# A change to a kernel

A Trainium2 kernel in raw Bass. Each change is traced through the code before it is run; then its result is given, and at the end why.

## The inputs

From the reference program:

~~~python
kernel_name = 'mk_gnn_ffn_d2_gnn_r32_6ed72a'
~~~

The reference program's inputs, by name, type and shape:

~~~text
x: float32 [3125, 256]
src: int32 [50000]
dst: int32 [50000]
edge_attr_3: float32 [50000, 3]
edge_type_64: int32 [50000]
L0_gnn_query_emb: float32 [256]
L0_gnn_Wq: float32 [256, 256]
L0_gnn_bq: float32 [256]
L0_gnn_Wk: float32 [256, 256]
L0_gnn_bk: float32 [256]
L0_gnn_Wv: float32 [256, 256]
L0_gnn_bv: float32 [256]
L0_gnn_rel_w: float32 [64, 64]
L0_gnn_Wo: float32 [256, 256]
L0_gnn_bo: float32 [256]
L0_gnn_gamma: float32 [256]
L0_gnn_beta: float32 [256]
L0_ffn_attention_mask: float32 [8, 1, 1, 128]
L0_ffn_wr: float32 [256, 1]
L0_ffn_br: float32 [1]
L0_ffn_w1: float32 [256, 1024]
L0_ffn_b1: float32 [1024]
L0_ffn_w2: float32 [1024, 256]
L0_ffn_b2: float32 [256]
L1_gnn_lin_src_w0: float32 [64, 64]
L1_gnn_lin_src_w1: float32 [64, 64]
L1_gnn_lin_dst_w0: float32 [64, 64]
L1_gnn_lin_dst_w1: float32 [64, 64]
L1_gnn_tp1_w00: float32 [64, 64]
L1_gnn_tp1_w11: float32 [64, 64]
L1_gnn_tp1_w01: float32 [64, 64]
L1_gnn_tp1_w10: float32 [64, 64]
L1_gnn_tp2_w00: float32 [64, 64]
L1_gnn_tp2_w11: float32 [64, 64]
L1_gnn_tp2_w01: float32 [64, 64]
L1_gnn_tp2_w10: float32 [64, 64]
L1_gnn_lin_hidden_w0: float32 [64, 64]
L1_gnn_lin_hidden_w1: float32 [64, 64]
L1_gnn_lin_scalar_w: float32 [64, 64]
L1_ffn_Wr: float32 [256, 8]
L1_ffn_W1s: float32 [256, 1024]
L1_ffn_b1s: float32 [1024]
L1_ffn_W2s: float32 [1024, 256]
L1_ffn_b2s: float32 [256]
L1_ffn_W1p: float32 [8, 256, 1024]
L1_ffn_b1p: float32 [8, 1024]
L1_ffn_W2p: float32 [8, 1024, 256]
L1_ffn_b2p: float32 [8, 256]
~~~

## The kernel

This version passes the check below. Parts that the changes do not touch are left out, as marked.

~~~python
from contextlib import ExitStack
import numpy as np
import concourse.bass as bass
from concourse import mybir
ALU = mybir.AluOpType
ACT = mybir.ActivationFunctionType
F32 = mybir.dt.float32
BF16 = mybir.dt.bfloat16
I32 = mybir.dt.int32
U32 = mybir.dt.uint32
AX = mybir.AxisListType
ENGINE = mybir.EngineType
ds = bass.ds
N = 3125
E = 50000
D = 256
P = 125
NT = N // P
G = 5
NG = NT // G
H, HD = 4, 64
# ... lines 22 to 25 left out
STEPS = T // U
ER_T = -(-E // (EP * U)) * U
TX = T + 8 * U
REC = 8
R_SRC, R_LO, R_TYPE, R_VEC, R_DST = 0, 1, 2, 3, 6
BIG = 1.0e30
FF = 1024
NF = FF // 128
NE = 8
KEPT = max(1, N // 2) - 1
EPS = 1e-5
# ... lines 37 to 41 left out
CT = 128 // H
# ... lines 43 to 47 left out
SPLIT = (0, 320, G * P)
# ... lines 49 to 51 left out
        self.nc, self.ctx = nc, ctx
# ... lines 53 to 59 left out
class Chain:
    def __init__(self, eng, sem):
        self.eng, self.sem, self.n = eng, sem, 0
    def __call__(self, ins):
        self.n += 1
        ins.then_inc(self.sem, 1)
        self.eng.wait_ge(self.sem, self.n)
# ... lines 67 to 71 left out
        sem = Sems(nc, ctx)
# ... lines 73 to 76 left out
        block = ctx.enter_context(nc.Block())
# ... lines 78 to 91 left out
        def _(dve):
            ch = Chain(dve, s_cast)
            dve.wait_ge(s_made, 7)
            ch(dve.tensor_copy(m.iota[:, :], iota_i[:, :]))
            ch(dve.tensor_copy(m.part[:, :], part_i[:, :]))
@stage
def build_sort(nc, m, a, x_room, rows, vec, half):
    FULL, REST = E // EP, E % EP
    NE_T = ER_T
    ST = NE_T // U
    NB = 4
    BT = NE_T // NB
    PART = 14
    NH = NT + 1
    RR, RP, RK = 4, 4, 3
    STATS, NORM, QKV = 0, 14, 20
    with ExitStack() as ctx:
        sem = Sems(nc, ctx)
        def sb(name, shape, dt=F32):
            return ctx.enter_context(nc.sbuf_tensor(f"o_{name}", shape, dt))
        def ps(name, parts=128):
            return ctx.enter_context(nc.psum_tensor(f"o_{name}", [parts, 512], F32))
# ... lines 114 to 117 left out
        hi = sb("hi", [EP, NE_T])
        lo = sb("lo", [EP, NE_T])
# ... lines 120 to 123 left out
        turned = sb("turned", [BT, NB, EP])
# ... lines 125 to 136 left out
        row = [sb(f"row{r}", [EP, U * EP]) for r in range(RR)]
        row_lo = [sb(f"row_lo{r}", [EP, U * EP], BF16) for r in range(RR)]
        lo_hot_t = [sb(f"lo_hot_t{b}", [EP, U, EP]) for b in range(2)]
        junk = sb("junk", [EP, U, EP], BF16)
# ... lines 141 to 155 left out
        h_t = [sb(f"h_t{b}", [128, 2, P]) for b in range(2)]
        kv = [sb(f"kv{r}", [P, 2 * D]) for r in range(RK)]
        qf = [sb(f"qf{b}", [P, D]) for b in range(2)]
        ps_t, ps_vk, ps_q, ps_cnt = ps("ps_t"), ps("ps_vk"), ps("ps_q"), ps("ps_cnt")
        ps_base = [ps(f"ps_base{b}") for b in range(2)]
        s_dst, s_src, s_type, s_vec, s_x = [sem("o_" + n) for n in ("dst", "src", "type", "vec", "x")]
        s_w = sem("o_w")
# ... lines 163 to 175 left out
        s_sum = sem("o_sum")
        s_nt = sem("o_nt")
        s_row = [sem(f"o_row{r}") for r in range(RR)]
# ... lines 179 to 189 left out
        s_sq = sem("o_sq")
        s_norm = sem("o_norm")
# ... lines 192 to 196 left out
        s_tr = sem("o_tr")
        s_ht = sem("o_ht")
# ... lines 199 to 204 left out
        block = ctx.enter_context(nc.Block())
# ... lines 206 to 527 left out
            def normalise(j):
                dve.tensor_scalar(m.h[:, j, :], m.x[:, j, :], mean[:, j, 0:1], rstd[:, j:j + 1],
                                  ALU.subtract, ALU.mult).then_inc(s_norm, 1)
# ... lines 531 to 585 left out
        sem = Sems(nc, ctx)
        s_rec = [sem(f"s_recl{i}") for i in range(4)]
        s_src = sem("s_src")
        block = ctx.enter_context(nc.Block())
        cut = [0, TX // 4, TX // 2, 3 * TX // 4, TX]
        view = m.rec_d.rearrange("(t p) c -> p t c", p=EP)
        @block.sync
        def _(sp):
            for i in range(0, 4, 2):
                sp.dma_start(m.rec[:, cut[i]:cut[i + 1], :], view[:, cut[i]:cut[i + 1], :]).then_inc(s_rec[i], 16)
        @block.scalar
        def _(act):
            for i in range(1, 4, 2):
                act.dma_start(m.rec[:, cut[i]:cut[i + 1], :], view[:, cut[i]:cut[i + 1], :]).then_inc(s_rec[i], 16)
        @block.vector
        def _(dve):
            for i in range(4):
                dve.wait_ge(s_rec[i], 16)
            dve.tensor_copy(m.src[:, :], m.rec[:, :, R_SRC]).then_inc(s_src, 1)
# ... lines 605 to 607 left out
        sem = Sems(nc, ctx)
        s_ch = sem("s_vec")
        s_sq = sem("s_sq")
        sq = ctx.enter_context(nc.sbuf_tensor("vsq", [EP, TX, 3], F32))
        n2 = ctx.enter_context(nc.sbuf_tensor("vn2", [EP, TX], F32))
        block = ctx.enter_context(nc.Block())
        @block.scalar
        def _(act):
            act.wait_ge(s_ch, 2)
            act.activation(n2[:, :], n2[:, :], ACT.Sqrt).then_inc(s_sq, 1)
        @block.vector
        def _(dve):
            ch = Chain(dve, s_ch)
            vec = m.rec[:, :, R_VEC:R_VEC + 3]
            ch(dve.tensor_tensor(sq[:, :, :], vec, vec, ALU.mult))
            ch(dve.tensor_reduce(n2[:, :], sq[:, :, :], AX.X, ALU.add))
            dve.wait_ge(s_sq, 1)
            ch(dve.tensor_scalar(n2[:, :], n2[:, :], 1e-12, None, ALU.add))
            ch(dve.reciprocal(n2[:, :], n2[:, :]))
            ch(dve.tensor_tensor(m.unit[:, :, :], vec, n2[:, :, None].to_broadcast([EP, TX, 3]), ALU.mult))
            ch(dve.tensor_tensor(sq[:, :, :], m.unit[:, :, :], m.unit[:, :, :], ALU.mult))
            ch(dve.tensor_reduce(m.unit2[:, :], sq[:, :, :], AX.X, ALU.add))
@stage
def layer_norm(nc, m, tag, x, y, gamma=None, beta=None):
    with ExitStack() as ctx:
        sem = Sems(nc, ctx)
        st = ctx.enter_context(nc.sbuf_tensor(f"st_{tag}", [P, NT, 6], F32))
        mv = ctx.enter_context(nc.sbuf_tensor(f"mv_{tag}", [P, NT, 2], F32))
        rs = ctx.enter_context(nc.sbuf_tensor(f"rs_{tag}", [P, NT], F32))
        s_st = sem(f"s_st_{tag}")
        s_sq = sem(f"s_sq_{tag}")
        s_ch = sem(f"s_ch_{tag}")
        block = ctx.enter_context(nc.Block())
# ... lines 641 to 664 left out
        def _(act):
            act.wait_ge(s_ch, 5)
            act.activation(rs[:, :], rs[:, :], ACT.Sqrt).then_inc(s_sq, 1)
@stage
def add_all(nc, tag, pairs):
    with ExitStack() as ctx:
        s_ch = Sems(nc, ctx)(f"s_add_{tag}")
        block = ctx.enter_context(nc.Block())
        @block.vector
        def _(dve):
            ch = Chain(dve, s_ch)
            for out, x, y in pairs:
                ch(dve.tensor_tensor(out, x, y, ALU.add))
@stage
def project(nc, m, tag, prepare, weights, width, finish, keep=None, halves=2, own=0, slot0=None, between=None,
            on_sync=None):
    NW = len(weights)
    with ExitStack() as ctx:
        sem = Sems(nc, ctx)
# ... lines 684 to 686 left out
        ps_t = ctx.enter_context(nc.psum_tensor(f"ps_t_{tag}", [128, 6, 256], F32))
        ps_o = ctx.enter_context(nc.psum_tensor(f"ps_o_{tag}", [128, 6, 256], F32))
        s_prep = sem(f"s_prep_{tag}")
        s_tr = sem(f"s_tr_{tag}")
# ... lines 691 to 693 left out
        s_own = sem(f"s_own_{tag}")
        block = ctx.enter_context(nc.Block())
        if on_sync is not None:
            @block.sync
            def _(sp):
                def finished(g):
                    sp.wait_ge(s_fin, NW * g + 2 * NW + 1)
                on_sync(sp, sem, finished)
# ... lines 702 to 709 left out
            def ch(ins):
                count[0] += 1
                ins.then_inc(s_own, 1)
                dve.wait_ge(s_own, base[0] + count[0])
# ... lines 714 to 764 left out
        def _(act):
            def body(g, b):
                act.wait_ge(s_tr, g + 3)
                act.wait_ge(s_fin, NW * g + 1)
                view = ps_t[:, 0:G, :].rearrange("p u (k n) -> p u k n", k=2)[:, :, 0:halves, 0:P]
                if keep is not None:
                    for k in range(halves):
                        act.activation(keep(g, k), view[:, :, k, :], ACT.Copy)
                act.activation(rows_t[b][:, :, 0:halves, :], view, ACT.Copy).then_inc(s_evac, 1)
            groups(act, body)
            body(NG - 1, (NG - 1) % 2)
# ... lines 776 to 782 left out
def build_links(nc, m):
    W = NC * 128
    with ExitStack() as ctx:
        sem = Sems(nc, ctx)
        def sb(name, shape, dt=F32):
            return ctx.enter_context(nc.sbuf_tensor(f"k_{name}", shape, dt))
# ... lines 789 to 791 left out
        last = sb("last", [EP, H])
        turned = sb("turned", [STEPS, 2 * U * EP], BF16)
# ... lines 794 to 800 left out
        s_ch = sem("k_ch")
        s_pe = sem("k_pe")
        s_act = sem("k_act")
        s_out = sem("k_out")
        block = ctx.enter_context(nc.Block())
        marks = {}
        @block.vector
        def _(dve):
# ... lines 809 to 820 left out
            row = dt.rearrange("p c e -> p (c e)")
# ... lines 822 to 859 left out
        def _(act):
            act.wait_ge(s_pe, 1)
            act.activation(turned[:, :], ps_r[:, :], ACT.Copy).then_inc(s_act, 1)
            act.wait_ge(s_ch, marks["cut"])
            act.activation(m.cut[:, :], m.cut[:, :], ACT.Copy, scale=-BIG).then_inc(s_act, 1)
        @block.sync
        def _(sp):
            sp.wait_ge(s_act, 1)
            sp.dma_start(m.rows_d[:, :], turned[:, :]).then_inc(s_out, 16)
            sp.wait_ge(s_out, 16)
@stage
def build_attention(nc, m, room):
    W = U * EP
    HW = HD + 1
    R = 3
    with ExitStack() as ctx:
        sem = Sems(nc, ctx)
        used = [0]
        def sb(name, shape, dt=F32):
            return ctx.enter_context(nc.sbuf_tensor(f"a_{name}", shape, dt))
        def part(n):
# ... lines 881 to 890 left out
        turned, top = part(128), part(128)
        ends = part(2 * H).rearrange("p (c h) -> p c h", c=2)
        mine = part(2 * CT).rearrange("p (c t) -> p c t", c=2)
# ... lines 894 to 902 left out
        ps_q = [ctx.enter_context(nc.psum_tensor(f"a_psq{b}", [EP, U, D], F32)) for b in range(2)]
# ... lines 904 to 908 left out
        s_row = [sem(f"a_row{r}") for r in range(R)]
        s_kv = [sem(f"a_kv{r}") for r in range(R)]
        s_go = sem("a_go")
        s_ht = sem("a_ht")
# ... lines 913 to 916 left out
        s_sum = sem("a_sum")
# ... lines 918 to 923 left out
        s_ch = sem("a_ch")
        s_w = sem("a_w")
        s_fac = sem("a_fac")
        block = ctx.enter_context(nc.Block())
# ... lines 928 to 954 left out
        def _(sp):
            for s in range(STEPS):
                if s >= R:
                    sp.wait_ge(s_ht, s - R + 1)
                sp.dma_start(rowb[s % R][:, :], m.rows_d[s:s + 1, :].to_broadcast([128, 2 * W])
                             ).then_inc(s_row[s % R], 16)
# ... lines 961 to 985 left out
        def _(pe):
            def queries(s):
                b = s % 2
                pe.wait_ge(s_ht, s + 1)
                tiles = node_tiles(s, ENGINE.PE)
# ... lines 991 to 1058 left out
        def _(dve):
# ... lines 1060 to 1108 left out
            def scans(c, left, right):
                at = c * 128
# ... lines 1111 to 1121 left out
            def across(c):
                at = c * CT
# ... lines 1124 to 1163 left out
            tiles = None
            for now in range(STEPS + LAG + 2):
# ... lines 1166 to 1179 left out
                if 0 <= v < STEPS:
                    tiles = node_tiles(v, ENGINE.DVE)
# ... lines 1182 to 1198 left out
def build_geometric(nc, m):
    MW = D
    R = 4
    AHEAD = 2
    with ExitStack() as ctx:
        sem = Sems(nc, ctx)
        def sb(name, shape, dt=F32):
            return ctx.enter_context(nc.sbuf_tensor(name, shape, dt))
# ... lines 1207 to 1216 left out
        vec = [sb(f"g_vec{b}", [EP, U, 192]) for b in range(2)]
# ... lines 1218 to 1220 left out
        ps_t = ctx.enter_context(nc.psum_tensor("g_pst", [128, U, EP], F32))
        ps_h = ctx.enter_context(nc.psum_tensor("g_psh", [64, U, EP], F32))
# ... lines 1223 to 1227 left out
        s_y = sem("g_y")
        s_tr = sem("g_tr")
        s_ut = sem("g_ut")
        s_h = sem("g_h")
# ... lines 1232 to 1243 left out
        s_sum = sem("g_sum")
        block = ctx.enter_context(nc.Block())
# ... lines 1246 to 1258 left out
        def _(act):
            def turned(s, b):
                act.wait_ge(s_tr, s + 1)
                act.activation(ut[b][:, :, :], ps_t[:, :, :], ACT.Copy).then_inc(s_ut, 1)
# ... lines 1263 to 1265 left out
            def exps(s, b):
# ... lines 1267 to 1270 left out
                for u in range(U):
                    act.activation(ex[b][:, u, :], ps_o[b][:, u, 192:256], ACT.Exp, bias=nm[b][:, u:u + 1],
                                   accum_out=z[b][:, u:u + 1])
# ... lines 1274 to 1295 left out
        def _(pe):
            def turn(s, r):
                pe.wait_ge(s_y, s + 1)
                for u in range(U):
                    last = pe.transpose(ps_t[:, u, :], rows[r][:, u, 0:128], m.ident[:, :])
                last.then_inc(s_tr, 1)
# ... lines 1302 to 1340 left out
        def _(dve):
# ... lines 1342 to 1363 left out
            def step(s, r):
                b = r % 2
                last = s == STEPS
                tiles = node_tiles_of(nc, m, s - 1, ENGINE.DVE) if s else None
# ... lines 1368 to 1416 left out
def build_geometric_weights(nc, m, a):
# ... lines 1418 to 1423 left out
    with ExitStack() as ctx:
        sem = Sems(nc, ctx)
        w = ctx.enter_context(nc.sbuf_tensor("gw_w", [64, 12, 64], F32))
        wt = ctx.enter_context(nc.sbuf_tensor("gw_wt", [64, 6, 64], F32))
# ... lines 1428 to 1431 left out
        ps = [ctx.enter_context(nc.psum_tensor(f"gw_ps{i}", [64, 8, 64], F32)) for i in range(3)]
        s_in = sem("gw_in")
        s_tr = sem("gw_tr")
# ... lines 1435 to 1437 left out
        block = ctx.enter_context(nc.Block())
        LS0, LS1, T00, T11, T01, T10, U00, U11, U01, U10, LH0, LH1 = range(12)
        @block.sync
        def _(sp):
            for i, n in enumerate(names):
                sp.dma_start(w[:, i, :], a["L1_gnn_" + n]).then_inc(s_in, 16)
            sp.wait_ge(s_ev, 7)
            sp.dma_start(m.w_h[64:128, :], up[:, 0, :]).then_inc(s_mv, 16)
            sp.dma_start(m.w_o[64:128, 0:192], up[:, 1:4, :].rearrange("p c d -> p (c d)")).then_inc(s_mv, 16)
            sp.dma_start(m.w_d[64:128, 0, 64:128], m.w_d[0:64, 0, 0:64]).then_inc(s_mv, 16)
            sp.dma_start(m.w_l[64:128, :], up[:, 4, :]).then_inc(s_mv, 16)
            sp.wait_ge(s_mv, 64)
        @block.tensor
        def _(pe):
            i64 = m.ident[0:64, 0:64]
            pe.wait_ge(s_in, 16 * 12)
            for k, i in enumerate((LS0, LS1, T00, T11, T01, T10)):
                last = pe.transpose(ps[0][:, k, :], w[:, i, :], i64)
            last.then_inc(s_tr, 1)
# ... lines 1457 to 1459 left out
            last.then_inc(s_tr, 1)
# ... lines 1461 to 1465 left out
            last.then_inc(s_tr, 1)
# ... lines 1467 to 1475 left out
            last.then_inc(s_tr, 1)
        @block.vector
        def _(dve):
            dve.wait_ge(s_tr, 1)
            dve.tensor_copy(wt[:, :, :], ps[0][:, 0:6, :]).then_inc(s_ev, 1)
            dve.wait_ge(s_tr, 2)
            dve.tensor_copy(pr[:, :, :], ps[1][:, 0:4, :]).then_inc(s_ev, 1)
            dve.wait_ge(s_tr, 3)
            dve.tensor_scalar(abt[:, :, :], ps[2][:, 0:4, :], kap, None, ALU.mult).then_inc(s_ev, 1)
            dve.tensor_scalar(ab[:, :, :], ps[2][:, 4:6, :], kap, None, ALU.mult).then_inc(s_ev, 1)
            dve.memset(m.w_d[:, :, :], 0.0).then_inc(s_z, 1)
            dve.wait_ge(s_tr, 4)
# ... lines 1488 to 1494 left out
            dve.tensor_scalar(up[:, 3, :], ps[1][:, 4, :], sq3 * ctp, None, ALU.mult).then_inc(s_ev, 1)
# ... lines 1496 to 1501 left out
            dve.tensor_scalar(m.w_d[0:64, 1, 128:192], ps[1][:, 5, :], ctp, None, ALU.mult).then_inc(s_ev, 1)
@stage
def feed_forward(nc, m, tag, act_func, net, gate=None, later=None, rows=False, room=None):
    with ExitStack() as ctx:
        sem = Sems(nc, ctx)
        def sb(name, shape, dt=F32):
            return ctx.enter_context(nc.sbuf_tensor(f"{name}_{tag}", shape, dt))
        w1 = sb("w1", [128, 2, FF])
        w2 = sb("w2", [128, NF, D])
        b1 = sb("b1", [128, NF])
        b2 = sb("b2", [P, D])
        hs = sb("hs", [128, NF, G * P]) if room is None else room
        t = sb("t", [P, G, D]) if gate is not None else None
        ps_h = [ctx.enter_context(nc.psum_tensor(f"ps_h{b}_{tag}", [128, 1024], F32)) for b in range(2)]
        ps_y = ctx.enter_context(nc.psum_tensor(f"ps_y_{tag}", [128, 6, 256], F32))
        s_w = sem(f"s_w_{tag}")
        s_h = sem(f"s_h_{tag}")
        s_g = sem(f"s_g_{tag}")
        s_y = sem(f"s_y_{tag}")
        s_t = sem(f"s_t_{tag}")
        s_ch = sem(f"s_ch_{tag}")
# ... lines 1523 to 1525 left out
        block = ctx.enter_context(nc.Block())
        @block.sync
        def _(sp):
            with nc.allow_non_contiguous_dma(reason="biases down the partitions, 4 KB each"):
                sp.dma_start(w1[:, :, :], net[0].rearrange("(k p) f -> p k f", p=128)).then_inc(s_w, 16)
                sp.dma_start(b1[:, :], net[1].rearrange("(c p) -> p c", p=128)).then_inc(s_w, 16)
                sp.dma_start(w2[:, :, :], net[2].rearrange("(c p) d -> p c d", p=128)).then_inc(s_w, 16)
                sp.dma_start(b2[:, :], net[3].rearrange("(o d) -> o d", o=1).to_broadcast([P, D])).then_inc(s_w, 16)
# ... lines 1534 to 1542 left out
            def _(pool):
                on_pool(pool)
        @block.tensor
        def _(pe):
            pe.sem_inc(s_g, 2)
            pe.wait_ge(s_w, 64)
            with pe.Fori(0, NG) as n:
                for c in range(NF):
                    pe.wait_ge(s_g, n * NF + c + 1)
# ... lines 1552 to 1557 left out
                    last.then_inc(s_h, 1)
                pe.wait_ge(s_t, n + 1)
                pe.wait_ge(s_g, n * NF + NF + 2)
# ... lines 1561 to 1564 left out
                last.then_inc(s_y, 1)
        @block.scalar
        def _(act):
            act.sem_inc(s_y, 1)
            act.wait_ge(s_w, 64)
            with act.Fori(0, NG) as n:
                act.wait_ge(s_y, n + 1)
                for c in range(NF):
                    act.wait_ge(s_h, n * NF + c + 1)
                    for i in range(2):
                        last = act.activation(hs[:, c, SPLIT[i]:SPLIT[i + 1]],
                                              ps_h[c % 2][:, 512 * i:512 * i + SPLIT[i + 1] - SPLIT[i]],
                                              act_func, bias=b1[:, c:c + 1])
                    last.then_inc(s_g, 1)
        @block.vector
        def _(dve):
            dve.sem_inc(s_t, 1)
            dve.wait_ge(s_w, 64)
            with dve.Fori(0, NG) as n:
                x = m.x[:, ds(n * G, G), :]
                bias = b2[:, None, :].to_broadcast([P, G, D])
                if gate is None:
                    dve.tensor_tensor(x, x, bias, ALU.add).then_inc(s_ch, 1)
                    dve.wait_ge(s_ch, 2 * n + 1)
                    dve.wait_ge(s_y, n + 2)
                    dve.tensor_tensor(x, x, ps_y[0:P, 0:G, :], ALU.add).then_inc(s_t, 1)
                    dve.wait_ge(s_t, n + 2)
                    dve.sem_inc(s_ch, 1)
                else:
                    dve.wait_ge(s_y, n + 2)
                    dve.tensor_tensor(t[:, :, :], ps_y[0:P, 0:G, :], bias, ALU.add).then_inc(s_t, 1)
                    dve.wait_ge(s_t, n + 2)
                    dve.tensor_tensor(t[:, :, :], t[:, :, :], gate(n).to_broadcast([P, G, D]), ALU.mult
                                      ).then_inc(s_ch, 1)
                    dve.wait_ge(s_ch, 2 * n + 1)
# ... lines 1600 to 1657 stand in the diff
        sem = Sems(nc, ctx)
        def sb(name, shape, dt=F32):
            return ctx.enter_context(nc.sbuf_tensor(f"r_{name}", shape, dt))
        mx = sb("mx", [P, NT])
        p = sb("p", [P, NT, NE])
        sm = sb("sm", [P, NT])
        cmp_ = sb("cmp", [P, NT, NE])
        rank = sb("rank", [P, NT, NE])
        sel = sb("sel", [P, NT, NE])
        tot = sb("tot", [P, NT, NE])
        upto = sb("upto", [P, NT, NE])
        cnt = sb("cnt", [P, NE])
        cnt_i = sb("cnt_i", [P, 2, NE], I32)
        end = sb("end", [P, NE])
        place = sb("place", [P, NT, NE])
        passed = sb("passed", [1, ETX, NE])
        of_tile = sb("of_tile", [1, ETX])
        ps = ctx.enter_context(nc.psum_tensor("r_ps", [P, 2, 512], F32))
        s_ch = sem("r_ch")
        s_ex = sem("r_ex")
        s_pe = sem("r_pe")
        block = ctx.enter_context(nc.Block())
        shape = [P, NT, NE]
        marks = {}
        @block.scalar
        def _(act):
            act.wait_ge(s_ch, 2)
            act.activation(p[:, :, :], m.mask[:, :, :], ACT.Exp).then_inc(s_ex, 1)
        @block.vector
        def _(dve):
# ... lines 1688 to 1707 left out
            dve.wait_ge(s_pe, 1)
# ... lines 1709 to 1740 left out
        def _(pe):
            flat = sel.rearrange("p j e -> p (j e)")
            pe.wait_ge(s_ch, marks["sel"])
            pe.matmul(ps[:, 0, 0:NT * NE], m.ones[0:P, 0:P], flat, start=True, stop=True)
            pe.matmul(ps[:, 1, 0:NT * NE], m.after[0:P, 0:P], flat, start=True, stop=True).then_inc(s_pe, 1)
def send_rows(nc, m, ctx, sem):
    none = ctx.enter_context(nc.sbuf_tensor("n_none", [EP, ETX], U32))
    s_zero = sem("n_zero")
# ... lines 1749 to 1751 left out
    def on_pool(pool):
        pool.memset(none[:, :], 0).then_inc(s_zero, 1)
# ... lines 1754 to 1760 left out
    def fill(sp):
        sp.wait_ge(s_zero, 1)
        with nc.allow_non_contiguous_dma(reason="one word a row, once"):
# ... lines 1764 to 1767 left out
        with nc.allow_non_contiguous_dma(reason="one word a row, once"):
# ... lines 1769 to 1772 left out
def build_experts(nc, m, a):
    with ExitStack() as ctx:
        sem = Sems(nc, ctx)
        def sb(name, shape, dt=F32):
            return ctx.enter_context(nc.sbuf_tensor(f"e_{name}", shape, dt))
        w1, w2 = m.w1, m.w2
        flat = m.h_t.rearrange("p k n -> p (k n)")
        own = [flat[:, b * 2 * FF:(b + 1) * 2 * FF].rearrange("p (k f) -> p k f", k=2) for b in range(2)]
        b1 = sb("b1", [128, NE, NF])
        b2 = sb("b2", [128, NE, D])
# ... lines 1783 to 1787 left out
        ps_h = [ctx.enter_context(nc.psum_tensor(f"e_psh{b}", [128, NF, EP], F32)) for b in range(2)]
        ps_y = [ctx.enter_context(nc.psum_tensor(f"e_psy{b}", [EP, 512], F32)) for b in range(2)]
# ... lines 1790 to 1793 left out
        s_tr = sem("e_tr")
        s_xt = sem("e_xt")
        s_h = sem("e_h")
        s_own = sem("e_own")
        s_g = sem("e_g")
        s_y = sem("e_y")
        s_ys = sem("e_ys")
        s_out = [sem(f"e_out{b}") for b in range(2)]
        block = ctx.enter_context(nc.Block())
# ... lines 1803 to 1807 left out
        def _(sp):
            with nc.allow_non_contiguous_dma(reason="biases down the partitions"):
                sp.dma_start(b1[:, :, :], a["L1_ffn_b1p"].rearrange("e (c p) -> p e c", p=128)).then_inc(s_b, 16)
# ... lines 1811 to 1819 left out
        def _(pool):
            for t in range(ET):
                if t >= ER:
                    pool.wait_ge(s_tr, t - ER + 1)
                    pool.sem_inc(s_go, 1)
                pool.indirect_dma_start(out=rows[t % ER][:, :], out_offset=None, in_=m.h2_d[:, :],
                                        in_offset=bass.IndirectOffsetOnAxis(ap=m.rows_of[:, t:t + 1], axis=0)
                                        ).then_inc(s_x[t % ER], 16)
        @block.tensor
        def _(pe):
            def turn(t):
                r = t % ER
                pe.wait_ge(s_x[r], 16 * (t // ER) + 16)
                if t:
                    pe.wait_ge(s_xt, t)
                for k in range(2):
                    last = pe.transpose(ps_x[:, k, :], rows[r][:, k * 128:(k + 1) * 128], m.ident[:, :])
                last.then_inc(s_tr, 1)
            def layer1(t):
# ... lines 1839 to 1849 left out
            def layer2(t):
                b = t % 2
                e = expert(pe, t)
                pe.wait_ge(s_g, t + 1)
                if t >= 2:
                    pe.wait_ge(s_ys, t - 1)
                for c in range(NF):
                    last = pe.matmul(ps_y[b][:, 0:D], ht[b][:, c, :], w2[:, e, c, :], start=c == 0, stop=c == NF - 1)
                last.then_inc(s_y, 1)
# ... lines 1859 to 1870 left out
        def _(act):
            def turned(t):
                act.wait_ge(s_tr, t + 1)
                if t >= 2:
                    act.wait_ge(s_h, 2 * t - 2)
                act.activation(xt[t % 2][:, :, :], ps_x[:, 0:2, :], ACT.Copy).then_inc(s_xt, 1)
            def gelu(t):
                e = expert(act, t)
                if t >= 2:
                    act.wait_ge(s_y, t - 1)
                for c in range(NF):
                    if c % (NF // 2) == 0:
                        act.wait_ge(s_h, 2 * t + c // (NF // 2) + 1)
                    last = act.activation(ht[t % 2][:, c, :], ps_h[t % 2][:, c, :], ACT.Gelu, bias=b1[:, e, c:c + 1])
                last.then_inc(s_g, 1)
# ... lines 1886 to 1896 left out
        def _(dve):
            def choose(t):
                e = expert(dve, t)
                if t >= 2:
                    dve.wait_ge(s_h, 2 * t - 2)
                dve.tensor_copy(own[t % 2][:, :, :], w1[:, e, :, :]).then_inc(s_own, 1)
# ... lines 1903 to 1905 left out
            for t in range(ET):
# ... lines 1907 to 1910 left out
                dve.wait_ge(s_y, t + 1)
                if t >= 2:
                    dve.wait_ge(s_out[b], 16 * (t // 2))
                dve.tensor_tensor(y[b][:, :], ps_y[b][:, 0:D], b2[:, e, :], ALU.add).then_inc(s_ys, 1)
@stage
def combine_experts(nc, m):
    with ExitStack() as ctx:
        sem = Sems(nc, ctx)
# ... lines 1919 to 1922 left out
        s_y = [sem(f"c_y{u}") for u in range(G)]
        s_add = sem("c_add")
        s_done = sem("c_done")
        block = ctx.enter_context(nc.Block())
        @block.scalar
        def _(act):
            def slots(g):
                for k in range(TOP):
                    act.activation(place[k][:, :], m.place[:, ds(g * G, G), k], ACT.Copy).then_inc(s_slot, 1)
            slots(0)
            with act.Fori(1, NG) as g:
                for u in range(G):
                    act.wait_ge(s_y[u], 16 * TOP * g)
                slots(g)
        @block.gpsimd
        def _(pool):
            def gather(g):
# ... lines 1940 to 1944 left out
                for u in range(G):
                    for k in range(TOP):
                        pool.indirect_dma_start(out=y[u][k][:, :], out_offset=None, in_=m.y_d[:, :],
                                                in_offset=bass.IndirectOffsetOnAxis(ap=place[k][:, u:u + 1], axis=0)
                                                ).then_inc(s_y[u], 16)
# ... lines 1950 to 1953 left out
        def _(dve):
            with dve.Fori(0, NG) as g:
                for u in range(G):
                    dve.wait_ge(s_y[u], 16 * TOP * g + 16 * TOP)
# ... lines 1958 to 1966 left out
def move(nc, tag, loads):
    with ExitStack() as ctx:
        sem = Sems(nc, ctx)
        s = [sem(f"mv_{tag}{i}") for i in range(2)]
        block = ctx.enter_context(nc.Block())
        def issue(eng, mine, s_mine):
            for dst, src in mine:
                eng.dma_start(dst, src).then_inc(s_mine, 16)
            if mine:
                eng.wait_ge(s_mine, 16 * len(mine))
        @block.sync
        def _(sp):
            issue(sp, loads[0::2], s[0])
        @block.scalar
        def _(act):
            issue(act, loads[1::2], s[1])
def build_l0(nc, m, a, x_room, rows, vec, half):
    with ExitStack() as l0:
        def sb(name, shape, dt=F32, to=l0):
            return to.enter_context(nc.sbuf_tensor(name, shape, dt))
# ... lines 1987 to 1995 left out
            m.cut = sb("cut", [128, NC * 128 + 1], BF16, to=l1)
# ... lines 1997 to 2005 left out
        with ExitStack() as c1:
# ... lines 2007 to 2016 left out
            def fetch(sp, sem, finished):
# ... lines 2018 to 2025 left out
                sp.wait_ge(s_back, 16 * 2 * NG * len(PARTS))
                sp.wait_ge(s_x, 16 * len(PARTS))
            def normalise(dve, g, slot, ch):
                gs = ds(g * G, G)
                shape = [P, G, H, HD]
                ch(dve.tensor_tensor(hd(slot[:, :, :]), m.agg[:, gs, :, 0:HD],
                                     rd[:, gs, :, None].to_broadcast(shape), ALU.mult))
                dve.wait_ge(s_back, 16 * 2 * NG * len(PARTS))
                ch(dve.tensor_tensor(hd(tmp[:, :, :]), hd(m.v[:, gs, :]), dz[:, gs, :, None].to_broadcast(shape),
                                     ALU.mult))
                return dve.tensor_tensor(slot[:, :, :], slot[:, :, :], tmp[:, :, :], ALU.add)
            def residual(dve, g, c, ps, ch):
                ch(dve.tensor_tensor(tmp[:, :, :], ps, bo[:, None, :].to_broadcast([P, G, D]), ALU.add))
                return dve.tensor_tensor(y[:, ds(g * G, G), :], tmp[:, :, :], m.h[:, ds(g * G, G), :], ALU.add)
            project(nc, m, "wo", normalise, [wo], D, residual, own=3, on_sync=fetch)
        with ExitStack() as c1:
            gb = [sb(f"gb{i}", [P, D], to=c1) for i in range(2)]
            move(nc, "gb", [(gb[0][:, :], vec(a["L0_gnn_gamma"])), (gb[1][:, :], vec(a["L0_gnn_beta"]))])
            layer_norm(nc, m, "n1", y, m.v, gb[0], gb[1])
        add_all(nc, "l0", [(m.x[:, :, :], m.x[:, :, :], m.v[:, :, :])])
class Memory:
    pass
def build(nc, a, out):
    m = Memory()
    with ExitStack() as top:
        def sb(name, shape, dt=F32, to=top):
            return to.enter_context(nc.sbuf_tensor(name, shape, dt))
        def dram(name, shape, dt=F32):
            return nc.dram_tensor(name, shape, dt, kind="Internal").ap()
        m.rec_d = dram("rec_d", [TX * EP, REC])
        m.dst_rows_d = dram("dst_rows_d", [ER_T, EP])
        m.lo_rows_d = dram("lo_rows_d", [ER_T, EP], BF16)
        m.nt_d = dram("nt_d", [T], I32)
        m.kv_d = dram("kv_d", [N, 2 * D])
        m.n_d = dram("n_d", [N, D])
        m.rows_d = dram("rows_d", [STEPS, 2 * U * EP], BF16)
        m.h_d = dram("h_d", [N, D + 192])
# ... lines 2063 to 2069 stand in the diff
        m.after = sb("after", [128, 128])
        m.iota = sb("iota", [128, 128])
        m.part = sb("part", [128, 1])
        x_room = sb("x", [128, NT * D])
        m.x = x_room[0:P, :].rearrange("p (j d) -> p j d", d=D)
        edges = top.enter_context(ExitStack())
        m.node_tile = sb("node_tile", [1, T], I32, to=edges)
        m.rec = sb("rec", [EP, TX, REC], to=edges)
        m.src = sb("src", [EP, TX], U32, to=edges)
        rows = lambda ap: ap.rearrange("(j p) d -> p j d", p=P)
        vec = lambda ap, n=P: ap.rearrange("(o d) -> o d", o=1).to_broadcast([n, ap.shape[0]])
        half = lambda ap: ap.rearrange("(k p) n -> p k n", p=128)
        build_constants(nc, m)
        build_l0(nc, m, a, x_room, rows, vec, half)
        m.h = sb("h", [P, NT, D], to=edges)
# ... lines 2085 to 2111 stand in the diff
            m.w_o = sb("w_o", [128, 256], to=c0)
            m.w_d = sb("w_d", [128, 2, 192], to=c0)
            m.w_s = sb("w_s", [64, 64], to=c0)
            m.w_l = m.w_o[:, 192:256]
            move(nc, "w_s", [(m.w_s[:, :], a["L1_gnn_lin_scalar_w"])])
            scale_logits(nc, m)
            build_geometric_weights(nc, m, a)
            m.agg = sb("agg", [P, NT, D], to=c0)
            spun = m.agg[:, :, 0:192]
            def vectors(dve, g, slot, ch):
                ch(dve.memset(slot[:, :, 192:256], 0.0))
                return dve.tensor_copy(slot[:, :, 0:192].rearrange("p u (k c) -> p u k c", k=3),
                                       m.h[:, ds(g * G, G), 64:256].rearrange("p u (c k) -> p u k c", k=3))
            def turned_back(dve, g, c, ps, ch):
                return dve.tensor_copy(spun[:, ds(g * G, G), :].rearrange("p u (c k) -> p u k c", k=3),
                                       ps.rearrange("p u (k c) -> p u k c", k=3))
            project(nc, m, "wd", vectors, [m.w_d], 192, turned_back, own=1)
            plain, turned = rows(m.h_d[:, 0:D]), rows(m.h_d[:, D:D + 192])
            move(nc, "h", [io for p in PARTS for io in ((plain[p, :, :], m.h[p, :, :]),
                                                        (turned[p, :, :], spun[p, :, :]))])
            build_geometric(nc, m)
            add_all(nc, "l1", [(m.x[:, :, :], m.x[:, :, :], m.h[:, :, :]), (m.x[:, :, :], m.x[:, :, :], m.agg[:, :, :])])
        edges.close()
        m.mask = sb("mask1", [P, NT, NE])
        m.gate = sb("gate", [P, NT, TOP])
# ... lines 2137 to 2140 left out
        with ExitStack() as c0:
            m.h_t = sb("h_t1", [128, 2, N], to=c0)
            with ExitStack() as c1:
                m.h = sb("h1", [P, NT, D], to=c1)
                wr = sb("wr1", [128, 2, NE], to=c1)
# ... lines 2146 to 2176 left out
        block = ctx.enter_context(nc.Block())
        @block.vector
        def _(dve):
            Chain(dve, s)(dve.tensor_scalar(m.w_s[:, :], m.w_s[:, :], 0.125, None, ALU.mult))
# ... lines 2181 to 2184 left out
        block = ctx.enter_context(nc.Block())
        @block.vector
        def _(dve):
            ch = Chain(dve, s)
            ch(dve.tensor_scalar(dz[:, :, :], m.agg[:, :, :, HD], 0.0, None, ALU.is_equal))
            ch(dve.tensor_tensor(rd[:, :, :], m.agg[:, :, :, HD], dz[:, :, :], ALU.add))
            ch(dve.reciprocal(rd[:, :, :], rd[:, :, :]))
# ... lines 2192 to 2213 left out
~~~

## The check

Each version is built for the chip and then run in the instruction-level simulator with its race detector on. The run must end, and the outputs must be finite and agree with the reference within bounds. A version can fail by a data race, a semaphore race, a deadlock, NaN or inf, wrong values, a read of memory that it has not written, or a refusal by the build. The simulator fills memory that was never written with NaN and refuses most reads of bytes that still belong to an earlier tile.

## Change 1, to the kernel above

~~~diff
--- before.py
+++ after.py
@@ -1600,58 +1600,270 @@
                     dve.tensor_tensor(x, x, t[:, :, :], ALU.add).then_inc(s_ch, 1)
                     dve.wait_ge(s_ch, 2 * n + 2)
 @stage
-def build_top(nc, m):
+def build_chosen(nc, m, a):
+    UNITS = 3
+    RANKED = (3, 10, 17, 24, NT)
     with ExitStack() as ctx:
         sem = Sems(nc, ctx)
-        ps = ctx.enter_context(nc.psum_tensor("t_ps", [NT, 512], F32))
-        wt = ctx.enter_context(nc.sbuf_tensor("t_wt", [NT, P], F32))
-        row = ctx.enter_context(nc.sbuf_tensor("t_row", [P, N], F32))
-        junk = ctx.enter_context(nc.sbuf_tensor("t_junk", [P, 4, N], BF16))
-        part = ctx.enter_context(nc.sbuf_tensor("t_part", [P, NT, 4], F32))
-        rank = ctx.enter_context(nc.sbuf_tensor("t_rank", [P, NT], F32))
-        s_pe = sem("t_pe")
-        s_wt = sem("t_wt")
-        s_d = sem("t_d")
-        s_r = sem("t_r")
-        s_part = sem("t_part")
-        s_ch = sem("t_ch")
+        def sb(name, shape, dt=F32):
+            return ctx.enter_context(nc.sbuf_tensor(f"d_{name}", shape, dt))
+        def ps(name, banks):
+            return ctx.enter_context(nc.psum_tensor(f"d_{name}", [128, 512 * banks], F32))
+        w1 = sb("w1", [128, 2, FF])
+        w2 = sb("w2", [128, NF, D])
+        b1 = sb("b1", [128, NF])
+        b2 = sb("b2", [P, D])
+        wr = sb("wr", [128, 2])
+        wr_all = sb("wr_all", [128, 2, P])
+        br = sb("br", [P, 1])
+        st = sb("st", [P, NT, 6])
+        mv = sb("mv", [P, NT])
+        rs = sb("rs", [P, NT])
+        h_t = sb("h_t", [128, 2, N])
+        hs = sb("hs", [128, NF, G * P])
+        row = sb("row", [P, N])
+        junk = sb("junk", [P, 4, N], BF16)
+        own = sb("own", [P, G, P])
+        w = sb("w", [P, NT])
+        part = sb("part", [P, NT, 4])
+        rank = sb("rank", [P, NT])
+        ps_h = [ps(f"psh{b}", 2) for b in range(2)]
+        ps_y = [ps(f"psy{b}", 1) for b in range(2)]
+        ps_t = ps("pst", 1)
+        ps_w = ps("psw", 1)
+        s_wr = sem("d_wr")
+        s_in = sem("d_in")
+        s_zero = sem("d_zero")
+        s_st = sem("d_st")
+        s_ch = sem("d_ch")
+        s_sq = sem("d_sq")
+        s_norm = sem("d_norm")
+        s_sum = sem("d_sum")
+        s_all = sem("d_all")
+        s_tr = sem("d_tr")
+        s_ht = sem("d_ht")
+        s_wmm = sem("d_wmm")
+        s_row = sem("d_row")
+        s_own = sem("d_own")
+        s_w = sem("d_w")
+        s_h = sem("d_h")
+        s_g = sem("d_g")
+        s_y = sem("d_y")
+        s_e = sem("d_e")
+        s_part = sem("d_part")
+        s_gate = sem("d_gate")
         block = ctx.enter_context(nc.Block())
+        banks = (ps_t, *ps_y)
+        SPANS = ((0, G), (G, NT))
+        STEPS_LN = 8
+        def tiles(g, i):
+            return range(g * G + 2 * i, g * G + min(2 * i + 2, G))
+        @block.sync
+        def _(sp):
+            with nc.allow_non_contiguous_dma(reason="a few hundred words, once"):
+                sp.dma_start(wr[:, :], a["L0_ffn_wr"].rearrange("(k p) o -> p (k o)", p=128)).then_inc(s_wr, 16)
+                sp.dma_start(br[:, :], a["L0_ffn_br"].rearrange("(o d) -> o d", o=1).to_broadcast([P, 1])
+                             ).then_inc(s_wr, 16)
+                sp.dma_start(w1[:, :, :], a["L0_ffn_w1"].rearrange("(k p) f -> p k f", p=128)).then_inc(s_in, 16)
+                sp.dma_start(b1[:, :], a["L0_ffn_b1"].rearrange("(c p) -> p c", p=128)).then_inc(s_in, 16)
+                sp.dma_start(w2[:, :, :], a["L0_ffn_w2"].rearrange("(c p) d -> p c d", p=128)).then_inc(s_in, 16)
+                sp.dma_start(b2[:, :], a["L0_ffn_b2"].rearrange("(o d) -> o d", o=1).to_broadcast([P, D])
+                             ).then_inc(s_in, 16)
         @block.tensor
         def _(pe):
-            pe.transpose(ps[:, 0:P], m.w[:, :], m.ident[0:P, 0:P]).then_inc(s_pe, 1)
-        @block.sync
-        def _(sp):
-            sp.wait_ge(s_wt, 1)
-            sp.dma_start(m.wrow_d.rearrange("(j p) -> j p", p=P), wt[:, :]).then_inc(s_d, 16)
-            sp.wait_ge(s_d, 16)
-            sp.dma_start(row[:, :], m.wrow_d.rearrange("(o n) -> o n", o=1).to_broadcast([P, N])).then_inc(s_r, 16)
+            def turn(g, i):
+                q = UNITS * g + i
+                pe.wait_ge(s_norm, tiles(g, i)[-1] + 1)
+                if q >= 3:
+                    pe.wait_ge(s_ht, q - 2)
+                for n, j in enumerate(tiles(g, i)):
+                    for k in range(2):
+                        at = (2 * n + k) * 128
+                        last = pe.transpose(banks[q % 3][:, at:at + P], m.h[:, j, k * 128:(k + 1) * 128],
+                                            m.ident[0:P, 0:P])
+                last.then_inc(s_tr, 1)
+            def weigh(g, i):
+                n = 2 * g + i
+                pe.wait_ge(s_ht, UNITS * g + UNITS)
+                if n == 0:
+                    pe.wait_ge(s_all, 1)
+                else:
+                    pe.wait_ge(s_row, n)
+                lo, hi = g * G * P + SPLIT[i], g * G * P + SPLIT[i + 1]
+                for k in range(2):
+                    last = pe.matmul(ps_w[0:P, 0:hi - lo], wr_all[:, k, :], h_t[:, k, lo:hi], start=k == 0, stop=k == 1)
+                last.then_inc(s_wmm, 1)
+            def layer1(g):
+                if g == 0:
+                    pe.wait_ge(s_in, 64)
+                for c in range(NF):
+                    n = g * NF + c
+                    if n >= 2:
+                        pe.wait_ge(s_g, n - 1)
+                    for i in range(2):
+                        lo, hi = g * G * P + SPLIT[i], g * G * P + SPLIT[i + 1]
+                        for k in range(2):
+                            last = pe.matmul(ps_h[c % 2][:, 512 * i:512 * i + hi - lo], w1[:, k, c * 128:(c + 1) * 128],
+                                             h_t[:, k, lo:hi], start=k == 0, stop=k == 1)
+                    last.then_inc(s_h, 1)
+            def layer2(g, i):
+                q = UNITS * g + i
+                if q == 0:
+                    pe.wait_ge(s_ht, UNITS * NG)
+                if q >= 2:
+                    pe.wait_ge(s_e, q - 1)
+                for n, j in enumerate(tiles(g, i)):
+                    u = j - g * G
+                    for c in range(NF):
+                        if u == 0:
+                            pe.wait_ge(s_g, g * NF + c + 1)
+                        last = pe.matmul(ps_y[q % 2][0:P, n * D:(n + 1) * D], hs[:, c, u * P:(u + 1) * P], w2[:, c, :],
+                                         start=c == 0, stop=c == NF - 1)
+                last.then_inc(s_y, 1)
+            for g in range(NG):
+                for i in range(UNITS):
+                    turn(g, i)
+                for i in range(2):
+                    weigh(g, i)
+                if g == 0:
+                    layer1(0)
+            for g in range(NG):
+                if g:
+                    layer1(g)
+                for i in range(UNITS):
+                    layer2(g, i)
+        @block.scalar
+        def _(act):
+            def root(n):
+                lo, hi = SPANS[n]
+                act.wait_ge(s_ch, STEPS_LN * n + 5)
+                act.activation(rs[:, lo:hi], rs[:, lo:hi], ACT.Sqrt).then_inc(s_sq, 1)
+            def turned(g, i):
+                q, js = UNITS * g + i, tiles(g, i)
+                act.wait_ge(s_tr, q + 1)
+                view = banks[q % 3][:, 0:len(js) * 256].rearrange("p (j k c) -> p j k c", k=2, c=128)
+                act.activation(h_t[:, :, js[0] * P:(js[-1] + 1) * P].rearrange("p k (j c) -> p j k c", c=P),
+                               view[:, :, :, 0:P], ACT.Copy).then_inc(s_ht, 1)
+            def weighed(g, i):
+                act.wait_ge(s_wmm, 2 * g + i + 1)
+                lo, hi = g * G * P + SPLIT[i], g * G * P + SPLIT[i + 1]
+                act.activation(row[:, lo:hi], ps_w[0:P, 0:hi - lo], ACT.Identity, bias=br[:, 0:1]).then_inc(s_row, 1)
+            def gelu(g, c):
+                if g and c == 0:
+                    act.wait_ge(s_y, UNITS * g)
+                act.wait_ge(s_h, g * NF + c + 1)
+                for i in range(2):
+                    last = act.activation(hs[:, c, SPLIT[i]:SPLIT[i + 1]],
+                                          ps_h[c % 2][:, 512 * i:512 * i + SPLIT[i + 1] - SPLIT[i]],
+                                          ACT.Gelu_apprx_tanh, bias=b1[:, c:c + 1])
+                last.then_inc(s_g, 1)
+            act.wait_ge(s_wr, 32)
+            act.activation(wr_all[:, :, :], wr[:, :, None].to_broadcast([128, 2, P]), ACT.Copy).then_inc(s_all, 1)
+            root(0)
+            act.wait_ge(s_in, 64)
+            for g in range(NG):
+                for i in range(UNITS):
+                    turned(g, i)
+                for i in range(2):
+                    weighed(g, i)
+                if g == 0:
+                    for c in range(NF):
+                        if c == 3:
+                            root(1)
+                        gelu(0, c)
+            for g in range(1, NG):
+                for c in range(NF):
+                    gelu(g, c)
         @block.vector
         def _(dve):
-            dve.wait_ge(s_pe, 1)
-            dve.tensor_copy(wt[:, :], ps[:, 0:P]).then_inc(s_wt, 1)
-            dve.memset(part[:, :, :], 0.0).then_inc(s_part, 1)
-            dve.wait_ge(s_part, 1)
-            dve.wait_ge(s_r, 16)
-            for j in range(NT):
-                a, b = j * P, (j + 1) * P
-                mine = m.w[:, j:j + 1]
-                dve.wait_ge(s_part, j + 1)
+            def normalise(n):
+                lo, hi = SPANS[n]
+                js = slice(lo, hi)
+                for j in range(lo, hi):
+                    dve.bn_stats(st[:, j, :], m.x[:, j, :]).then_inc(s_st, 1)
+                dve.wait_ge(s_st, hi)
+                ch = Chain(dve, s_ch)
+                ch.n = STEPS_LN * n
+                ch(dve.tensor_tensor(mv[:, js], st[:, js, 1], st[:, js, 4], ALU.subtract))
+                ch(dve.tensor_tensor(mv[:, js], mv[:, js], mv[:, js], ALU.mult))
+                ch(dve.tensor_tensor(rs[:, js], st[:, js, 2], st[:, js, 5], ALU.add))
+                ch(dve.tensor_scalar(rs[:, js], rs[:, js], 1.0 / D, EPS, ALU.mult, ALU.add))
+                ch(dve.scalar_tensor_tensor(rs[:, js], mv[:, js], 0.25, rs[:, js], ALU.mult, ALU.add))
+                ch(dve.tensor_tensor(mv[:, js], st[:, js, 1], st[:, js, 4], ALU.add))
+                ch(dve.tensor_scalar(mv[:, js], mv[:, js], 0.5, None, ALU.mult))
+                dve.wait_ge(s_sq, n + 1)
+                ch(dve.reciprocal(rs[:, js], rs[:, js]))
+                assert ch.n == STEPS_LN * (n + 1)
+                for j in range(lo, hi):
+                    dve.tensor_scalar(m.h[:, j, :], m.x[:, j, :], mv[:, j:j + 1], rs[:, j:j + 1],
+                                      ALU.subtract, ALU.mult).then_inc(s_norm, 1)
+            def own_weights(g):
+                js = slice(g * G, (g + 1) * G)
+                dve.wait_ge(s_row, 2 * g + 2)
+                if g:
+                    dve.wait_ge(s_w, g)
+                dve.tensor_tensor(own[:, :, :], row[:, g * G * P:(g + 1) * G * P].rearrange("p (u n) -> p u n", u=G),
+                                  m.ident[0:P, None, 0:P].to_broadcast([P, G, P]), ALU.mult).then_inc(s_own, 1)
+                dve.wait_ge(s_own, g + 1)
+                dve.tensor_reduce(w[:, js], own[:, :, :], AX.X, ALU.add).then_inc(s_w, 1)
+            def order(j):
+                lo, hi = j * P, (j + 1) * P
+                mine = w[:, j:j + 1]
+                dve.wait_ge(s_part, j)
                 if j:
-                    dve.tensor_scalar(junk[:, 0, 0:a], row[:, 0:a], mine, None, ALU.is_ge, ALU.add,
+                    dve.tensor_scalar(junk[:, 0, 0:lo], row[:, 0:lo], mine, None, ALU.is_ge, ALU.add,
                                       accum_out=part[:, j, 0:1])
                 if j < NT - 1:
-                    dve.tensor_scalar(junk[:, 1, b:N], row[:, b:N], mine, None, ALU.is_gt, ALU.add,
+                    dve.tensor_scalar(junk[:, 1, hi:N], row[:, hi:N], mine, None, ALU.is_gt, ALU.add,
                                       accum_out=part[:, j, 1:2])
-                dve.tensor_scalar(junk[:, 2, a:b], row[:, a:b], mine, None, ALU.is_gt, ALU.add,
+                dve.tensor_scalar(junk[:, 2, lo:hi], row[:, lo:hi], mine, None, ALU.is_gt, ALU.add,
                                   accum_out=part[:, j, 2:3])
-                dve.scalar_tensor_tensor(junk[:, 3, 0:P], row[:, a:b], mine,
-                                         m.before[0:P, 0:P], ALU.is_equal, ALU.mult, accum_out=part[:, j, 3:4]
-                                         ).then_inc(s_part, 1)
-            dve.wait_ge(s_part, NT + 1)
-            ch = Chain(dve, s_ch)
-            ch(dve.tensor_reduce(rank[:, :], part[:, :, :], AX.X, ALU.add))
-            ch(dve.tensor_scalar(rank[:, :], rank[:, :], float(KEPT), None, ALU.is_lt))
-            ch(dve.tensor_tensor(m.w[:, :], m.w[:, :], rank[:, :], ALU.mult))
+                dve.scalar_tensor_tensor(junk[:, 3, 0:P], row[:, lo:hi], mine, m.before[0:P, 0:P],
+                                         ALU.is_equal, ALU.mult, accum_out=part[:, j, 3:4]).then_inc(s_part, 1)
+            def gates():
+                ch = Chain(dve, s_gate)
+                dve.wait_ge(s_part, NT)
+                ch(dve.tensor_reduce(rank[:, :], part[:, :, :], AX.X, ALU.add))
+                ch(dve.tensor_scalar(rank[:, :], rank[:, :], float(KEPT), None, ALU.is_lt))
+                ch(dve.tensor_tensor(w[:, :], w[:, :], rank[:, :], ALU.mult))
+            def biased(g, i):
+                q, js = UNITS * g + i, tiles(g, i)
+                if q == 0:
+                    dve.wait_ge(s_tr, UNITS * NG)
+                dve.wait_ge(s_y, q + 1)
+                dve.tensor_tensor(m.h[:, js[0]:js[-1] + 1, :],
+                                  ps_y[q % 2][0:P, 0:len(js) * D].rearrange("p (j d) -> p j d", d=D),
+                                  b2[:, None, :].to_broadcast([P, len(js), D]), ALU.add).then_inc(s_e, 1)
+            def gated(j):
+                dve.wait_ge(s_e, UNITS * (j // G) + j % G // 2 + 1)
+                dve.scalar_tensor_tensor(m.x[:, j, :], m.h[:, j, :], w[:, j:j + 1], m.x[:, j, :], ALU.mult, ALU.add)
+            dve.memset(part[:, :, :], 0.0).then_inc(s_zero, 1)
+            for n in range(2):
+                normalise(n)
+            dve.wait_ge(s_norm, NT)
+            dve.tensor_tensor(m.x[:, :, :], m.x[:, :, :], m.h[:, :, :], ALU.add).then_inc(s_sum, 1)
+            for g in range(NG):
+                own_weights(g)
+            dve.wait_ge(s_w, NG)
+            dve.wait_ge(s_zero, 1)
+            dve.wait_ge(s_sum, 1)
+            dve.wait_ge(s_in, 64)
+            done = 0
+            for g in range(NG):
+                per = RANKED[g] - done
+                for i in range(UNITS):
+                    upto = min(RANKED[g], done + (per - UNITS + 1 if i == 0 else 1))
+                    for j in range(done, max(upto, done)):
+                        order(j)
+                        done = j + 1
+                    if g == NG - 1 and i == 0:
+                        gates()
+                        for j in range(G * (NG - 1)):
+                            gated(j)
+                    biased(g, i)
+            assert done == NT
+            for j in range(G * (NG - 1), NT):
+                gated(j)
 @stage
 def build_router(nc, m):
     with ExitStack() as ctx:
@@ -2063,7 +2275,6 @@
         m.h2_d = dram("h2_d", [N, D])
         m.list_d = dram("list_d", [ETX * EP, 1], U32)
         m.y_d = dram("y_d", [ET * EP, D])
-        m.wrow_d = dram("wrow_d", [N])
         m.ident = sb("ident", [128, 128])
         m.ones = sb("ones", [128, 128])
         m.before = sb("before", [128, 128])
@@ -2085,27 +2296,7 @@
         m.unit = sb("unit", [EP, TX, 3], to=edges)
         m.unit2 = sb("unit2", [EP, TX], to=edges)
         build_unit(nc, m)
-        layer_norm(nc, m, "n2", m.x, m.h)
-        with ExitStack() as c0:
-            m.h_t = sb("h_t0", [128, 2, N], to=c0)
-            m.w = sb("w", [P, NT], to=c0)
-            with ExitStack() as c1:
-                wr = sb("wr", [128, 2, 1], to=c1)
-                br = sb("br", [P, 1], to=c1)
-                with nc.allow_non_contiguous_dma(reason="256 words, once"):
-                    move(nc, "wr", [(wr[:, :, :], half(a["L0_ffn_wr"])), (br[:, :], vec(a["L0_ffn_br"]))])
-                def copy_rows(dve, g, slot, ch):
-                    return dve.tensor_copy(slot[:, :, :], m.h[:, ds(g * G, G), :])
-                def keep(g, k):
-                    return m.h_t[:, k, ds(g * G * P, G * P)].rearrange("p (u n) -> p u n", u=G)
-                def take_w(dve, g, c, ps, ch):
-                    return dve.tensor_scalar(m.w[:, ds(g * G, G)], ps[:, :, 0], br[:, 0:1], None, ALU.add)
-                project(nc, m, "wr", copy_rows, [wr], 1, take_w, keep=keep)
-            build_top(nc, m)
-            add_all(nc, "f0", [(m.x[:, :, :], m.x[:, :, :], m.h[:, :, :])])
-            feed_forward(nc, m, "f0", ACT.Gelu_apprx_tanh,
-                         [a["L0_ffn_w1"], a["L0_ffn_b1"], a["L0_ffn_w2"], a["L0_ffn_b2"]],
-                         gate=lambda g: m.w[:, ds(g * G, G), None])
+        build_chosen(nc, m, a)
         layer_norm(nc, m, "n3", m.x, m.h)
         with ExitStack() as c0:
             m.w_h = sb("w_h", [128, 64], to=c0)
~~~

### Trace

1. The diff, hunk by hunk.
   - `build_top` becomes `build_chosen`, one block fusing layer norm, router weight, ranking, feed forward and gating. It takes eight PSUM banks (`ps_h` 2x2, `ps_y` 2x1, `ps_t`, `ps_w`) and 21 new semaphores. New SBUF includes `h_t`, `hs`, `row`, `junk`, `own`, `w`, `part`, `rank`.
   - `wrow_d` is dropped.
   - The call site drops `layer_norm` n2, `project` "wr", `build_top`, `add_all` f0 and `feed_forward` f0, and calls `build_chosen`.
   - Constants: NT = 3125 // 125 = 25, NG = 5, G = 5, UNITS = 3, RANKED = (3, 10, 17, 24, 25).

2. Does the space fit? PSUM: 4 + 2 + 1 + 1 = 8 banks, exactly the eight of the Trainium skill's "PSUM — Partial Sum Buffer". New SBUF per partition: w1 and w2 16384, h_t 25000, hs 20000, row 12500, junk 25000, own 2500, and about 3.5 KB of small tiles, roughly 105 KB. Residents are x 25600, h 25600, constants about 2.6 KB, and the edge arrays, whose exact T is left out; about 50000 edges over about 125 partitions give some 20 KB. That is well below 208 KiB.

3. Layer norm, `normalise(n)`. Spans are (0,5) and (5,25). `s_st` is waited for at 5 and then 25. The chain has five steps to the variance, two for the mean, and one reciprocal, giving 8 = STEPS_LN. `root(0)` waits for `s_ch` 5 and `root(1)` for 13. Steps 6 and 7 touch only `mv`, so ACT has `rs` to itself until `s_sq`. The variance (M2a + M2b)/256 + 0.25·d² is right for two halves of 128.

4. Transposes. `tiles(g, i)` gives 2, 2 and 1 tiles. Bank `q % 3` is reused under `pe.wait_ge(s_ht, q - 2)`: q = 3 waits for the evacuation of q = 0, and q = 14 waits for 12. At most four outputs at offsets 0 to 384, each 125 wide, fit one bank. `s_norm` is waited for at the last tile's index plus one. Are `ps_y` banks taken by layer 2 too early? `if q == 0: pe.wait_ge(s_ht, UNITS * NG)` closes that at 15.

5. Router weight. `weigh` waits for `s_ht` 3g + 3, and `s_all` or `s_row >= n`, so the single `ps_w` is read before it is rewritten. Pieces are 320 and 305 columns. `own_weights(g)` waits for `s_row` 2g + 2. Multiplying by the identity and summing gives w[p, j] = row[p, 125j + p], the same bits that the ranking compares. `own` is protected by `s_w`.

6. Does `root(1)` in the middle of ACT's gelu loop block? It follows gelu(0, 2) and needs `s_ch` 13 from DVE, which needs only `s_sq` 1 and its own steps. PE's layer1(0) waits only for `s_g`. DVE then waits for `s_sq` 2, which `root(1)` supplies. No cycle arises here.

7. Layers 1 and 2. For n = 2, layer1 waits for `s_g` 1; for n = 8, it waits for 7; `c % 2` equals `n % 2` because NF = 8. gelu(g, 0) waits for `s_y` 3g before overwriting `hs`. layer2 for q = 2 waits for `s_e` 1, so DVE must drain `biased(0, 0)`. The two groups in a `ps_y` bank run one after the other, so the second `start` clears only bits of a finished sum.

8. `biased` overwrites `m.h`. Its q == 0 wait, `s_tr` 15, says every transpose has read it, and DVE's own sum has passed `s_sum`. The values x + h + w·(ffn + b2) match the removed stages.

9. The interleaving of `order` with `biased`: is every rank issued before `gates()`? The lines are `per = RANKED[g] - done` and `upto = min(RANKED[g], done + (per - UNITS + 1 if i == 0 else 1))`.
   - g = 0: per = 3. i = 0 gives upto = 1, i = 1 gives 2, i = 2 gives 3. done = 3.
   - g = 1: per = 7. upto = 3 + 5 = 8, then 9, 10. done = 10.
   - g = 2: per = 7. upto = 15, 16, 17.
   - g = 3: per = 7. upto = 22, 23, 24. done = 24.
   - g = 4: per = 25 - 24 = 1. i = 0 gives 24 + (1 - 3 + 1) = 23, and `range(24, max(23, 24))` is empty. done stays 24.

10. At that same trip, `if g == NG - 1 and i == 0: gates()` runs. `gates` begins with `dve.wait_ge(s_part, NT)`, a wait for 25. Who increments `s_part`? Only `order`, once per call, on the last `scalar_tensor_tensor`. The memset of `part` now increments `s_zero`, not `s_part`. Orders 0 to 23 give 24.

11. Could order(24) arrive from elsewhere? It would be issued at g = 4, i = 1, where upto = 25, but on the same DVE stream after the wait. DVE therefore waits for an increment that stands behind the wait itself. `assert done == NT` holds in Python, since done reaches 25 at i = 1, so this assertion does not stop the build.

12. What happens around it: `biased(4, 0)` never runs, so `s_e` stays at 12. layer2 for q = 14 waits for `s_e` 13 and PE also stops. No other engine touches `s_part`.

13. Other places. The source rearrangement `"(k p) o -> p (k o)"` merges a unit dimension; the Trainium skill does not say how the builder treats it, so nothing rests on that. The accumulating `order` instructions keep their previous forms, with `part` zeroed and `s_zero` waited for.

14. Weighing: every printed hand-over closes except the `s_part` count. That one is independent of timing: DVE needs 25 with 24 issued before it. The forecast is a hang on the vector queue in `gates()`.

Verdict before the run: it deadlocks (chance of passing: 3 in 100).

### Result

The version deadlocked.

~~~text
DeadlockException: Deadlock detected!
simulate(): machine quiescent with 40 timeline(s) still parked — deadlock:
  core 0 I-31145: parked on SemWait { wait: SyncWait { sync_type: semaphore, id: 120, ant_name: Some("d_e"), wait_mode: sem_ge_imm, wait_value: Some(13), wait_reg: None }, receive_overhead_ns: 29 }
  core 0 I-31600: parked on SemWait { wait: SyncWait { sync_type: semaphore, id: 121, ant_name: Some("d_part"), wait_mode: sem_ge_imm, wait_value: Some(25), wait_reg: None }, receive_overhead_ns: 7 }
[cut]
~~~

## Trying a fix

Steps 9 to 12 found it: `d_part` parked at 25 is the wait in `gates()`, issued before `order(24)`; `d_e` parked at 13 is `layer2` at q = 14. The repair must rank tile 24 at g = 4, i = 0, by giving the first unit at least one rank.

~~~diff
--- before.py
+++ after.py
@@ -1853,5 +1853,5 @@
                 per = RANKED[g] - done
                 for i in range(UNITS):
-                    upto = min(RANKED[g], done + (per - UNITS + 1 if i == 0 else 1))
+                    upto = min(RANKED[g], done + (max(per - UNITS + 1, 1) if i == 0 else 1))
                     for j in range(done, max(upto, done)):
                         order(j)
~~~

At g = 4, i = 0, `upto` becomes 25, so `order(24)` precedes `gates()` and `s_part` can reach 25. Earlier groups keep their counts, since `per - UNITS + 1` is 1 or 5 there; later units find an empty range. `biased(4, 0)` then raises `s_e` to 13 and frees `layer2`. No space or semaphore is added. The remaining risk is the gating tail and the output values, which the hang kept from being checked. Chance of passing: 90 in 100.

The patched version passed the check.

The patched version passed, which confirms that the wait in `gates()` is met and that the outputs stay within bounds; it was not run on a chip. The patch cures the fault: `order(24)` now stands before the wait that counts it. One clause about the repair is too strong: "must rank tile 24 at g = 4, i = 0". An `order(24)` issued in group 3, with `RANKED[3]` at 25, would also precede the wait.

## Why change 1 failed

The deciding rule comes from the code: one in-order instruction stream must not wait for an increment issued later in itself. The Trainium skill's overview gives each engine its own instruction stream, synchronised by semaphores, so a chip would hang likewise (not run). Before the change, `build_top` issued all NT rankings in one loop and only then waited for `NT + 1`, the extra one being the memset's increment.

The trace in hindsight. The forecast was right. Steps 9 to 11 decided it, and step 12 also named the second parked wait; its count of twelve increments comes from the code. One clause of step 6 is false: "PE's layer1(0) waits only for `s_g`" leaves out `pe.wait_ge(s_in, 64)`, printed under `if g == 0:`. The loads on the sync queue satisfy that wait and depend on no other engine, so the step's finding of no cycle stands. Step 2's edge arrays rest on left-out lines ("about 125 partitions" is a guess), but the build went through and the simulator ran, so the space doubt is settled for the builder. The same holds for step 13's doubt about `"(k p) o -> p (k o)"`. The patched version keeps the hand-overs of steps 3 to 8 unchanged, which supports their closings under the simulator.

To carry over. When work is spread over loop trips by a computed quota and a consumer waits for the full count on the same engine's stream, run the quota by hand on the trip that holds the wait, above all for a short last share. An assertion on the total after the loop does not show that the work was issued before the wait.
